# A change to a kernel

A Trainium2 kernel in raw Bass. Each change is traced through the code before it is run; then its result is given, and at the end why.

## The inputs

From the reference program:

~~~python
kernel_name = 'mk_seq_preln_d1_jaxref_r4_4bebd8'
~~~

The reference program's inputs, by name, type and shape:

~~~text
L0_attn_x: float32 [4, 2048, 256]
L0_attn_Wq: float32 [256, 128]
L0_attn_bq: float32 [128]
L0_attn_Wk: float32 [256, 128]
L0_attn_bk: float32 [128]
L0_attn_Wv: float32 [256, 128]
L0_attn_bv: float32 [128]
L0_attn_Wa: float32 [256, 1]
L0_attn_ba: float32 [1]
L0_attn_Wb: float32 [256, 1]
L0_attn_bb: float32 [1]
L0_attn_Wg: float32 [256, 128]
L0_attn_bg: float32 [128]
L0_attn_Wo: float32 [128, 256]
L0_attn_bo: float32 [256]
L0_ffn_gamma_x: float32 [256]
L0_ffn_gamma_slot: float32 [256]
L0_ffn_slot_embeds: float32 [8, 128, 256]
L0_ffn_w1: float32 [256, 1024]
L0_ffn_w2: float32 [1024, 256]
~~~

## The kernel

This version passes the check below. Parts that the changes do not touch are left out, as marked.

~~~python
import math
from contextlib import ExitStack
import concourse.bass as bass
import numpy as np
from concourse import mybir
F32 = mybir.dt.float32
F16 = mybir.dt.float16
ALU = mybir.AluOpType
ACT = mybir.ActivationFunctionType
AX = mybir.AxisListType
P = 128
B = 4
T = 2048
D = 256
C = 128
KD = D // P
NCH = T // P
# ... lines 18 to 25 left out
HS = E_SLOTS // 2
# ... lines 27 to 32 left out
PARTS3 = ((0, 0), (0, 1), (1, 0))
BS = 16
# ... lines 35 to 50 stand in the diff
    return np.concatenate([np.asarray(p, np.float32) for p in parts], axis=1)
def attention(nc, io, x1_dram, X_dram, M_dram, ident_m, ident16, seT, w1s, w2s, XT0):
    held = []
    with ExitStack() as ctx:
        def sb(name, shape, dt=F32):
            return ctx.enter_context(nc.sbuf_tensor(name, shape, dt))
        def two(name, shape, dt=F32):
            return [sb(f"{name}_{q}_", shape, dt) for q in range(2)]
# ... lines 59 to 61 left out
        const = sb("a_const", [P, CONSTW])
# ... lines 63 to 95 left out
        kh = two("kh", [P, B, C])
        khd = two("khd", [P, B, C])
        kT = sb("kT", [P, B, P])
# ... lines 99 to 112 stand in the diff
        U = sb("U", [P, B, C])
        UT = sb("UT", [P, B, P])
# ... lines 115 to 141 left out
        bank = [ctx.enter_context(nc.psum_tensor(f"a_bank{n}", [P, 512], F32)) for n in range(8)]
        by_batch = [k[:, :].rearrange("p (b t) -> p b t", b=B) for k in bank]
        def side(ap, l, right):
            return ap.rearrange("p (m two h) -> p m two h", two=2, h=1 << l)[:, :, right, :]
        def packed(ap, l):
            return ap.rearrange("p (m h) -> p m h", h=1 << l)
        def over_batches(ap, n=P):
            return ap.rearrange("p (a t) -> p a t", a=1).broadcast_to([P, B, n])
        consts_in, cols_in, pool_consts, dve_consts = (
            sem("consts_in"), sem("cols_in"), sem("pool_consts"), sem("dve_consts"))
        x_in = [sem(f"x_in{q}") for q in range(2)]
# ... lines 153 to 158 left out
        (M_out, Mrep_in, tmp_ok, col_ok, base_ok, Z0_ok, ZT_ps, ZT_ok, P1T_ps, P1T_ok, Z_ps, Z_ok) = map(sem, (
            "M_out Mrep_in tmp_ok col_ok base_ok Z0_ok ZT_ps ZT_ok P1T_ps P1T_ok Z_ps Z_ok").split())
# ... lines 161 to 173 left out
        def steps(eng, step, looped=NCH // 2 - 2):
# ... lines 175 to 181 left out
        def live(c):
            return not isinstance(c, int) or 0 <= c < NCH
        def later(c, first):
            return not isinstance(c, int) or c >= first
        def value(eng, v):
            return v if isinstance(v, int) else eng.snap(eng.to_reg(v))
        def x_arrived(c, q):
            return 8 * (c - q) + 16
        def bcast(v, n):
# ... lines 191 to 208 stand in the diff
                if later(c, 1):
                    sp.wait_ge(base_ok, used)
                sp.dma_start(Mrep[:, :, :, :].rearrange("p s b t -> p (s b t)"),
                             M_dram.rearrange("e (a s) b t -> e a (s b t)", a=1).broadcast_to([NBK, BS, BS * B * BS]))\
                    .then_inc(Mrep_in, 16)
            def store_x1(c):
                sp.wait_ge(x1_ok, c + 2)
                sp.dma_start(x1_dram[:, bass.ds(c * P, P), :].rearrange("b p d -> p b d"), x1[:, :, :])\
                    .then_inc(x1_out, 16)
            def store_high(c):
                n = value(sp, c + 1)
                sp.wait_ge(consts_in, N_CONSTS)
                sp.wait_ge(Xh_ok, n)
                sp.dma_start(X_dram[0, :, bass.ds(c * P, P), :].rearrange("b p d -> p b d"), Xh[:, :, :])\
                    .then_inc(X_out, 16)
# ... lines 224 to 229 left out
            def load_XT0(first, past):
                sp.wait_ge(X_out, 32 * past + 32)
# ... lines 232 to 238 stand in the diff
                (wkv[:, :, C:2 * C], io["L0_attn_Wv"].rearrange("(k p) n -> p k n", p=P)),
                (wkv[:, :, 2 * C:2 * C + 1], io["L0_attn_Wa"].rearrange("(k p) n -> p k n", p=P)),
                (wkv[:, :, 2 * C + 1:], io["L0_attn_Wb"].rearrange("(k p) n -> p k n", p=P)),
                (const[:, P:], io["const"][:, P:]),
# ... lines 243 to 249 stand in the diff
                (gs[:, :], bcast(io["L0_ffn_gamma_slot"], D)),
                (gx_col[:, :], io["L0_ffn_gamma_x"].rearrange("(k p) -> p k", p=P)),
                (w1_in, io["L0_ffn_w1"].rearrange("(k p) n -> p k n", p=P)),
                (w2_in, io["L0_ffn_w2"].rearrange("(f p) n -> p f n", p=P)),
            ):
                sp.dma_start(dst, src, allow_slow_non_contiguous=True).then_inc(mix_in, 16)
            def step(i, q):
# ... lines 257 to 275 stand in the diff
        def _(pool):
            pool.dma_start(bq[:, :], io["L0_attn_bq"].rearrange("(p n) -> p n", n=1),
# ... lines 278 to 284 left out
            pool.memset(P1T[:, :, :], 0.0).then_inc(pool_consts, 1)
            pool.wait_ge(pool_consts, 1)
# ... lines 287 to 305 left out
            def key_norms(c):
# ... lines 307 to 312 left out
            def spread_beta(c):
                pool.wait_ge(ab_ok, c + 1)
                if later(c, 1):
                    pool.wait_ge(gam_ok, c)
                pool.tensor_tensor(db[:, :, :], over_batches(ident), ab[:, :, 1:2].broadcast_to([P, B, P]), ALU.mult)\
                    .then_inc(db_ok, 1)
            def decayed_keys(c, q):
                pool.wait_ge(kT_ok, c + 1)
                pool.wait_ge(gbc_ok, c + 1)
                pool.tensor_tensor(kTg[q][:, :, :], kT[:, :, :], gbc[q][:, :, :], ALU.mult).then_inc(kTg_ok, 1)
            def decayed_queries(c, q):
                pool.wait_ge(q_ok, c + 1)
                pool.wait_ge(gbc_ok, c + 1)
                if later(c, 2):
                    pool.wait_ge(OT_ps, c - 1)
                pool.tensor_tensor(qTg[q][:, :, :], qT[q][:, :, :], gbc[q][:, :, :], ALU.mult).then_inc(qTg_ok, 1)
# ... lines 329 to 335 stand in the diff
                pool.tensor_tensor(
                    Z[q][:, :, :].rearrange("p b (e t) -> p b e t", t=BS),
                    Zc[:, :, :].rearrange("p b (a t) -> p b a t", a=1).broadcast_to([P, B, NBK, BS]),
                    const[:, C_BLOCK:C_BLOCK + P].rearrange("p (a e t) -> p a e t", a=1, t=BS)
                    .broadcast_to([P, B, NBK, BS]), ALU.mult).then_inc(Z0_ok, 1)
            def output_norm(c):
# ... lines 342 to 344 left out
                pool.tensor_tensor(shift2[:, :], pool_zeros[:, :], mv2[:, :, 0], ALU.subtract).then_inc(shift2_a, 1)
                pool.wait_ge(shift2_a, n)
# ... lines 347 to 370 stand in the diff
                pool.wait_ge(sq_ok, 1)
                pool.tensor_scalar(srn[:, :], sn2[:, :], NORM_EPS2, None, ALU.max).then_inc(sn_g, 1)
# ... lines 373 to 376 left out
        def _(dve):
            dve.memset(R[:, :, :], 0.0).then_inc(R_ok, 1)
            dve.sem_inc(x1_ok, 1)
            dve.sem_inc(Xl_ok, 1)
            dve.memset(zeros[:, :], 0.0).then_inc(dve_consts, 1)
            dve.wait_ge(dve_consts, 1)
            def statistics_in(c, q, b):
                if b == 0:
                    n = value(dve, x_arrived(c, q))
                    dve.wait_ge(dve_consts, 1)
                    dve.wait_ge(x_in[q], n)
# ... lines 388 to 390 left out
            def moments_in(c, b):
                if b == 0:
                    n = value(dve, c + 1)
                    dve.wait_ge(dve_consts, 1)
                    dve.wait_ge(stats_ok, n)
                    if later(c, 1):
                        m = value(dve, c)
                        dve.wait_ge(dve_consts, 1)
                        dve.wait_ge(shift_ok, m)
                last = dve.bn_aggr(mv[:, b, :], stats[:, b, :])
# ... lines 401 to 407 stand in the diff
            def biases(c, q, b):
                if b == KV_ORDER[0] and later(c, 2):
                    dve.wait_ge(X0_ok, c - 1)
# ... lines 411 to 435 stand in the diff
                    col = const[:, C_EYE:C_EYE + 1].rearrange("p (a t) -> p a t", a=1).broadcast_to([P, B, BS - 1])
                else:
                    dve.wait_ge(col_ok, s)
                    col = Zc[:, :, s:s + 1].broadcast_to([P, B, BS - 1 - s])
                dve.tensor_tensor(tmp[:, :, s + 1:], Mrep[:, s, :, s + 1:], col, ALU.mult).then_inc(tmp_ok, 1)
            def column(c, s):
# ... lines 442 to 448 left out
                dve.tensor_tensor(Zc[:, :, s + 1:], old, tmp[:, :, s + 1:], ALU.subtract).then_inc(col_ok, 1)
            def columns_done(c):
                dve.wait_ge(col_ok, BS - 1)
                dve.sem_clear(tmp_ok)
# ... lines 453 to 462 stand in the diff
            def next_state(c, q, b):
                if b == 0:
# ... lines 465 to 467 left out
                if b == B - 1:
                    last.then_inc(R_ok, 1)
            def weights(c, q):
                dve.wait_ge(sc_ps, c + 1)
                dve.tensor_tensor(PT[:, :, :], by_batch[1], gamb[q][:, :, :], ALU.mult).then_inc(PT_ok, 1)
            def gated(c, q):
                dve.wait_ge(OT_ps, c + 1)
                dve.tensor_tensor(OT[:, :, :], by_batch[2], gateT[q][:, :, :], ALU.mult).then_inc(OT_ok, 1)
            def residual(c, q):
                dve.wait_ge(xres_ok, c + 1)
# ... lines 478 to 480 left out
                for h in range(2):
                    hs = slice(2 * h, 2 * h + 2)
                    dve.wait_ge(y_ps, 2 * c + h + 1)
# ... lines 484 to 496 stand in the diff
                dve.wait_ge(stats2_ok, n)
                for b in range(B):
# ... lines 499 to 503 left out
            def variance(c):
                dve.wait_ge(guard_ok, c + 1)
                dve.tensor_tensor(var2[:, :], mv2[:, :, 1], guard[:, :], ALU.max).then_inc(var2_ok, 1)
            def low_part(c):
                dve.wait_ge(Xh_ok, c + 1)
                dve.tensor_tensor(Xl[:, :, :], xf[:, :, :], Xh[:, :, :], ALU.subtract).then_inc(Xl_ok, 1)
            def mixture_weights(step):
# ... lines 511 to 540 left out
            def slots_low():
                dve.wait_ge(slh_ok, 1)
                dve.tensor_tensor(sp_l[:, :, :], slots_g[:, :, :], sp_h[:, :, :], ALU.subtract).then_inc(sll_ok, 1)
            def prepare():
# ... lines 545 to 548 left out
                dve.tensor_copy(ident_m[:, :], ident).then_inc(dve_consts, 1)
                for w, w2 in ((wkv, wkv2), (wqg, wqg2)):
                    dve.tensor_scalar(w2[0][:, :, :], w[:, :, :], WSCALE, None, ALU.mult).then_inc(dve_consts, 1)
                for n, (w, w2) in enumerate(((wkv, wkv2), (wqg, wqg2))):
                    dve.wait_ge(dve_consts, 3 + n)
                    dve.scalar_tensor_tensor(w2[1][:, :, :], w[:, :, :], WSCALE, w2[0][:, :, :],
                                             ALU.mult, ALU.subtract).then_inc(dve_consts, 1)
# ... lines 556 to 626 stand in the diff
            for dst, src in (
                (wqg[:, :, 0:C], io["L0_attn_Wq"].rearrange("(k p) n -> p k n", p=P)),
                (wqg[:, :, C:], io["L0_attn_Wg"].rearrange("(k p) n -> p k n", p=P)),
# ... lines 630 to 637 left out
            act.wait_ge(pool_consts, 1)
            act.sem_inc(x1_out, 16)
# ... lines 640 to 645 stand in the diff
                    last = act.activation(xn[:, b, :], x[q][:, b, :], ACT.Identity, bias=shift[:, b:b + 1],
# ... lines 647 to 653 stand in the diff
                act.wait_ge(kv_ok, B * (c + 1))
                for b in range(B):
                    last = act.activation(junk[:, b, :], kvab[q][:, b, 0:C], ACT.Square, accum_out=kn2[:, b:b + 1])
                last.then_inc(kn_ok, 1)
            def decay_and_step(c, q):
                act.activation(ab[:, :, :], kvab[q][:, :, 2 * C:], ACT.Sigmoid).then_inc(ab_ok, 1)
            def queries(c, q):
                if later(c, 2):
                    act.wait_ge(qTg_ok, c - 1)
                act.wait_ge(q_ps, c + 1)
                act.activation(qT[q][:, :, :], by_batch[5], ACT.Identity, bias=bq[:, 0:1], scale=1.0 / WSCALE)\
                    .then_inc(q_ok, 1)
            def keys(c, q):
# ... lines 667 to 672 left out
            def gates(c, q):
                if later(c, 2):
                    act.wait_ge(OT_ok, c - 1)
                act.wait_ge(gate_ps, c + 1)
                act.activation(gateT[q][:, :, :], by_batch[6], ACT.Sigmoid, bias=bg[:, 0:1], scale=1.0 / WSCALE)\
                    .then_inc(gate_ok, 1)
            def turned_keys(c):
                act.wait_ge(kT_ps, c + 1)
                if later(c, 1):
                    act.wait_ge(kTg_ok, c)
                act.copy(kT[:, :, :], by_batch[5]).then_inc(kT_ok, 1)
            def decayed(c, q):
                act.wait_ge(kh_ok, c + 1)
                act.wait_ge(gam_ok, c + 1)
# ... lines 687 to 692 left out
            def turned_Z(c, n):
                l = LEVELS[n]
# ... lines 695 to 703 stand in the diff
            def updates(c):
                act.wait_ge(U_ps, c + 1)
                act.copy(U[:, :, :], by_batch[2]).then_inc(U_ok, 1)
            def turned_updates(c):
                act.wait_ge(UT_ps, c + 1)
                act.copy(UT[:, :, :], by_batch[2]).then_inc(UT_ok, 1)
            def normalised(c):
# ... lines 711 to 716 left out
            def high_part(c):
                act.wait_ge(xf_ok, c + 1)
                act.wait_ge(X_out, 32 * c + 32)
                act.copy(Xh[:, :, :], xf[:, :, :]).then_inc(Xh_ok, 1)
# ... lines 721 to 725 left out
            def turned_slots(es):
                for e in es:
                    act.wait_ge(seT_ps, e + 1)
                    act.copy(seT[:, :, :, e * P:(e + 1) * P].rearrange("q s k n -> q (s k) n"),
                             bank[4 + e % 4][:, 0:256].bitcast(F16).rearrange("q (s n) -> q s n", n=P))\
                        .then_inc(seT_ok, 1)
# ... lines 732 to 777 stand in the diff
        def _(pe):
            pe.wait_ge(ident_in, 16)
            pe.wait_ge(dve_consts, 1)
            pe.wait_ge(pool_consts, 1)
            def turn_x(c, h):
                pe.wait_ge(xn_ok, c + 1)
                if later(c, 1):
                    pe.wait_ge((kT_ok, M_ok)[h], c)
                for k in range(KD):
                    for b in range(2):
                        at = (k * 2 + b) * P
# ... lines 789 to 795 stand in the diff
                    pe.wait_ge(kv_ok, B * c + KV_AT[0] + 1)
# ... lines 797 to 804 left out
            def features(c, h, into, done):
                pe.wait_ge(kv_ok, B * c + KV_AT[into - 4] + 1)
# ... lines 807 to 815 left out
            def queries(c):
                features(c, 0, 5, q_ps)
            def gates(c):
                features(c, 1, 6, gate_ps)
            def spread_alpha(c):
                pe.wait_ge(ab_ok, c + 1)
                for b in range(B):
                    last = pe.transpose(by_batch[7][:, b, :], ab[:, b, 0:1].broadcast_to([P, P]), ident)
                last.then_inc(alpha_ps, 1)
            def turn_keys(c, q):
# ... lines 826 to 830 left out
            def system(c):
# ... lines 832 to 836 left out
            def turn_Z(c, q, n):
                if n == 0:
                    pe.wait_ge(Z0_ok, c + 1)
                if n > 0 or later(c, 1):
                    pe.wait_ge(Z_ok, NLV * c + n)
                for b in range(B):
                    last = pe.transpose(by_batch[3][:, b, :], Z[q][:, b, :], ident)
# ... lines 844 to 869 stand in the diff
            def updates(c, q):
                pe.wait_ge(Z_ok, NLV * (c + 1))
# ... lines 872 to 875 left out
            def turn_updates(c):
                pe.wait_ge(U_ok, c + 1)
                for b in range(B):
                    last = pe.transpose(by_batch[2][:, b, :], U[:, b, :], ident)
                last.then_inc(UT_ps, 1)
            def next_state(c, q):
                pe.wait_ge(khd_ok, c + 1)
                for b in range(B):
                    last = pe.matmul(by_batch[0][:, b, :], khd[q][:, b, :], U[:, b, :], start=True, stop=True)
                last.then_inc(R_ps, 1)
            def scores(c, q):
# ... lines 887 to 891 left out
            def heads(c, q):
# ... lines 893 to 898 left out
            def outputs(c, last_one):
# ... lines 900 to 907 left out
            def turn_slots(es):
                pe.wait_ge(sll_ok, 1)
                pe.wait_ge(dve_consts, 2)
                for e in es:
# ... lines 912 to 914 left out
                    for s, part in enumerate((sp_h, sp_l)):
                        for k in range(KD):
                            at = (s * KD + k) * P
                            last = pe.transpose(half16[:, at:at + P], part[:, e, k * P:(k + 1) * P], ident16[:, :])
                    last.then_inc(seT_ps, 1)
# ... lines 920 to 986 stand in the diff
            @clearing.gpsimd
# ... lines 988 to 1006 left out
def moe(nc, x1_dram, X_dram, ident, seT, w1s, w2s, XT, out):
    with ExitStack() as ctx:
        def sb(name, shape, dt=F32):
            return ctx.enter_context(nc.sbuf_tensor("m_" + name, shape, dt))
        def two(name, shape, dt=F32):
            return [sb(f"{name}{p}", shape, dt) for p in range(2)]
        def sem(name):
            return ctx.enter_context(nc.semaphore("m_" + name))
# ... lines 1015 to 1056 left out
        pc = sem("pool_consts")
# ... lines 1058 to 1066 left out
        HB = NT // 2
        block = ctx.enter_context(nc.Block())
        @block.sync
        def _(sp):
# ... lines 1071 to 1097 left out
            with sp.Fori(0, B - 1) as b:
                sp.wait_ge(cT_ps, 2 * b + 2)
                load_XT(b + 1)
                done = sp.snap(sp.to_reg((2 * b + 2) * HB + 2))
# ... lines 1102 to 1117 left out
        def _(dve):
# ... lines 1119 to 1124 left out
            with dve.Fori(0, B) as b:
# ... lines 1126 to 1164 left out
                def slots_low(v):
                    dve.wait_ge(sTh_ok, 2 * b + v + 1)
                    dve.tensor_tensor(sTl[:, :, :].rearrange("q k n -> q (k n)"), sT_bank[:, :],
                                      sTh[:, :, :].rearrange("q k n -> q (k n)"), ALU.subtract).then_inc(sTl_ok, 1)
# ... lines 1169 to 1254 left out
        def _(act):
# ... lines 1256 to 1259 left out
            with act.Fori(0, B) as b:
# ... lines 1261 to 1304 left out
                def weights(h, p):
# ... lines 1306 to 1366 left out
        def _(pe):
# ... lines 1368 to 1371 left out
            with pe.Fori(0, B) as b:
# ... lines 1373 to 1384 left out
                def turn_maxima(z):
                    pe.wait_ge(cm_ok, 2 * NT * b + nb + (z + 1) * NT)
                    for e in range(QS):
                        at = z * HS + e * P
# ... lines 1389 to 1425 left out
                def turn_slots(v):
# ... lines 1427 to 1520 left out
def build(nc, io, out):
    with ExitStack() as ctx:
# ... lines 1523 to 1525 left out
        def sb(name, shape, dt=F32):
            return ctx.enter_context(nc.sbuf_tensor(name, shape, dt))
# ... lines 1528 to 1538 left out
def kernel(**inputs):
# ... lines 1540 to 1544 left out
    arrays, io = {}, {}
    for name in _INS + ["const"]:
        a = _np.ascontiguousarray(constants() if name == "const" else inputs[name])
        arrays[f"in_{name}_dram"] = a
        io[name] = nc.dram_tensor(f"in_{name}_dram", a.shape, _mybir.dt.from_np(a.dtype), kind="ExternalInput").ap()
# ... lines 1550 to 1553 left out
~~~

## The check

Each version is built for the chip and then run in the instruction-level simulator with its race detector on. The run must end, and the outputs must be finite and agree with the reference within bounds. A version can fail by a data race, a semaphore race, a deadlock, NaN or inf, wrong values, a read of memory that it has not written, or a refusal by the build. The simulator fills memory that was never written with NaN and refuses most reads of bytes that still belong to an earlier tile.

## Change 1, to the kernel above

~~~diff
--- before.py
+++ after.py
@@ -35,16 +35,19 @@
 NBK = P // BS
 LEVELS = (4, 5, 6)
 NLV = len(LEVELS)
-KV_ORDER = (1, 0, 2, 3)
+HP = P // 2
+CUTS = LEVELS[:2]
+NCUT = len(CUTS)
+KV_ORDER = (2, 0, 3, 1)
 KV_AT = {b: n for n, b in enumerate(KV_ORDER)}
 KV_BANK = (7, 5, 6, 7)
 C_ID, C_BLOCK, C_MASK = 0, P, 2 * P
-C_EYE = P * (2 + NLV)
+C_EYE = P * (2 + NCUT)
 CONSTW = C_EYE + BS
 def constants():
     s, t = np.arange(P)[:, None], np.arange(P)[None, :]
     parts = [np.eye(P), s // BS == t // BS]
-    for l in LEVELS:
+    for l in CUTS:
         h = 1 << l
         parts.append((s // (2 * h) == t // (2 * h)) & (s // h % 2 == 0) & (t // h % 2 == 1))
     parts.append(s % BS == np.arange(BS)[None, :])
@@ -99,14 +102,15 @@
         kTg = two("kTg", [P, B, P])
         gamb = two("gamb", [P, B, P])
         gbc = two("gbc", [P, B, P])
-        M = sb("M", [P, B, P])
-        moff = two("moff", [P, NLV, B, P])
+        M = two("M", [P, B, P])
+        moff = two("moff", [P, NCUT, B, P])
         Mrep = sb("Mrep", [P, BS, B, BS])
         tmp = sb("tmp", [P, B, BS])
         Zc = sb("Zc", [P, B, BS])
         Z = two("Z", [P, B, P])
         ZT = sb("ZT", [P, B * P // 2])
-        P1T = sb("P1T", [P, NLV, B * P])
+        P1T = sb("P1T", [P, NCUT, B * P])
+        P1T_h = sb("P1T_h", [P, B * HP])
         X0 = sb("X0", [P, B, C])
         S = sb("S", [P, B, C])
         R = sb("R", [P, B, C])
@@ -191,18 +195,14 @@
             return v.rearrange("(a n) -> a n", a=1).broadcast_to([P, n])
         @block.sync
         def _(sp):
-            def load(c, q):
-                if later(c, 2):
-                    n = value(sp, c - 1)
-                    sp.wait_ge(xn_ok, n)
-                    sp.wait_ge(xres_ok, n)
-                sp.dma_start(x[q][:, :, :], io["L0_attn_x"][:, bass.ds(c * P, P), :].rearrange("b p d -> p b d"))\
-                    .then_inc(x_in[q], 16)
-            def blocks_out(c):
+            def load_first(c):
+                sp.dma_start(x[c][:, :, :], io["L0_attn_x"][:, c * P:(c + 1) * P, :].rearrange("b p d -> p b d"))\
+                    .then_inc(x_in[c], 16)
+            def blocks_out(c, q):
                 sp.wait_ge(M_ok, c + 1)
                 for e in range(NBK):
                     sp.dma_start(M_dram[e],
-                                 M[e * BS:(e + 1) * BS, :, e * BS:(e + 1) * BS]).then_inc(M_out, 16)
+                                 M[q][e * BS:(e + 1) * BS, :, e * BS:(e + 1) * BS]).then_inc(M_out, 16)
             def blocks_in(c):
                 out, used = value(sp, 16 * NBK * (c + 1)), value(sp, c)
                 sp.wait_ge(M_out, out)
@@ -232,7 +232,7 @@
                 for s in range(2):
                     sp.dma_start_transpose(XT0[:, s * KD:(s + 1) * KD, first * P:past * P],
                                            X_dram[s, 0, first * P:past * P, :]).then_inc(XT0_in, 16)
-            load(0, 0)
+            load_first(0)
             sp.dma_start(const[:, C_ID:C_ID + P], io["const"][:, C_ID:C_ID + P]).then_inc(ident_in, 16)
             for dst, src in (
                 (wkv[:, :, 0:C], io["L0_attn_Wk"].rearrange("(k p) n -> p k n", p=P)),
@@ -243,7 +243,7 @@
                 (bo[:, :], bcast(io["L0_attn_bo"], D)),
             ):
                 sp.dma_start(dst, src, allow_slow_non_contiguous=True).then_inc(consts_in, 16)
-            load(1, 1)
+            load_first(1)
             for dst, src in (
                 (slots_in, io["L0_ffn_slot_embeds"].rearrange("e p d -> p e d")),
                 (gx[:, :], bcast(io["L0_ffn_gamma_x"], D)),
@@ -257,19 +257,16 @@
                 if isinstance(i, int) and i == NCH - 1:
                     sp.wait_ge(slg_ok, 1)
                     load_XT0(0, NCH - 1)
-                if live(i + 3):
-                    blocks_out(i + 3)
+                if live(i):
+                    store_high(i)
                 if live(i + 1):
                     store_x1(i + 1)
+                if live(i + 3):
+                    blocks_out(i + 3, 1 - q)
+                    blocks_in(i + 3)
                 if live(i):
                     store_low(i)
-                if live(i + 3):
-                    blocks_in(i + 3)
-                if live(i + 1):
-                    store_high(i + 1)
-                if live(i + 5) and live(i + 3):
-                    load(i + 5, 1 - q)
-            steps(sp, step, looped=NCH // 2 - 3)
+            steps(sp, step)
             load_XT0(NCH - 1, NCH)
             sp.wait_ge(XT0_in, 64)
         @block.gpsimd
@@ -329,7 +326,7 @@
             def cut(c, q, n):
                 pool.wait_ge(M_ok, c + 1)
                 at = C_MASK + n * P
-                pool.tensor_tensor(moff[q][:, n], M[:, :, :], over_batches(const[:, at:at + P]), ALU.mult)\
+                pool.tensor_tensor(moff[q][:, n], M[q][:, :, :], over_batches(const[:, at:at + P]), ALU.mult)\
                     .then_inc(moff_ok, 1)
             def spread_blocks(c, q):
                 pool.wait_ge(base_ok, c + 1)
@@ -347,24 +344,23 @@
                 pool.tensor_tensor(shift2[:, :], shift2[:, :], rvar[:, :], ALU.mult).then_inc(shift2_ok, 1)
             def step(i, q):
                 r = 1 - q
+                if live(i + 2):
+                    decayed_keys(i + 2, q)
+                    cut(i + 2, q, 1)
+                    cut(i + 2, q, 0)
+                if live(i):
+                    output_norm(i)
                 if live(i + 4):
                     norm(i + 4)
                 if live(i + 3):
-                    decayed_queries(i + 3, r)
-                    cut(i + 3, r, 0)
-                    cut(i + 3, r, 1)
-                if live(i + 1):
-                    output_norm(i + 1)
-                if live(i + 3):
-                    decayed_keys(i + 3, r)
+                    spread_beta(i + 3)
+                    key_norms(i + 3)
+                if live(i + 2):
+                    spread_blocks(i + 2, q)
+                if live(i + 3):
                     residual(i + 3, r)
-                    cut(i + 3, r, 2)
-                if live(i + 4):
-                    key_norms(i + 4)
-                if live(i + 3):
-                    spread_blocks(i + 3, r)
-                if live(i + 4):
-                    spread_beta(i + 4)
+                if live(i + 2):
+                    decayed_queries(i + 2, q)
                 if isinstance(i, int) and i == -2:
                     slot_norms()
             def slot_norms():
@@ -401,7 +397,7 @@
                 if b == B - 1:
                     last.then_inc(mv_ok, 1)
             def turned_low(c, h):
-                dve.wait_ge(xhT_ok, 2 * c + 1 + h)
+                dve.wait_ge(xhT_ok, 2 * c + 2 - h)
                 hs = slice(2 * h, 2 * h + 2)
                 dve.tensor_tensor(xlT[:, :, hs, :], bank[5 + h][:, :].rearrange("p (k b t) -> p k b t", k=KD, b=2),
                                   xhT[:, :, hs, :], ALU.subtract).then_inc(xlT_ok, 1)
@@ -411,25 +407,28 @@
                 dve.wait_ge(kv_ps, B * c + KV_AT[b] + 1)
                 dve.scalar_tensor_tensor(kvab[q][:, b, :], bank[KV_BANK[b]][:, 0:KVW], 1.0 / WSCALE, bkv[:, :],
                                          ALU.mult, ALU.add).then_inc(kv_ok, 1)
-            def decays(c, q):
-                dve.wait_ge(alpha_ps, c + 1)
-                dve.wait_ge(db_ok, c + 1)
-                for b in range(B):
+            def decays(c, q, h):
+                if h == 0:
+                    dve.wait_ge(alpha_ps, c + 1)
+                    dve.wait_ge(db_ok, c + 1)
+                for b in range(2 * h, 2 * h + 2):
                     last = dve.tensor_tensor_scan(gamb[q][:, b, :], by_batch[7][:, b, :], db[:, b, :], 0.0,
                                                   ALU.mult, ALU.add)
-                last.then_inc(gam_ok, 1)
-            def decays_from_start(c, q):
-                for b in range(B):
+                if h == 1:
+                    last.then_inc(gam_ok, 1)
+            def decays_from_start(c, q, h):
+                for b in range(2 * h, 2 * h + 2):
                     last = dve.tensor_tensor_scan(gbc[q][:, b, :], by_batch[7][:, b, :], zeros[:, :], 1.0,
                                                   ALU.mult, ALU.add)
-                last.then_inc(gbc_ok, 1)
+                if h == 1:
+                    last.then_inc(gbc_ok, 1)
             def system(c, q):
                 dve.wait_ge(gam_ok, c + 1)
                 dve.wait_ge(kk_ps, c + 1)
-                if later(c, 1):
-                    dve.wait_ge(moff_ok, NLV * c)
-                    dve.wait_ge(M_out, 16 * NBK * c)
-                dve.tensor_tensor(M[:, :, :], by_batch[6], gamb[q][:, :, :], ALU.mult).then_inc(M_ok, 1)
+                if later(c, 2):
+                    dve.wait_ge(moff_ok, NCUT * (c - 1))
+                    dve.wait_ge(M_out, 16 * NBK * (c - 1))
+                dve.tensor_tensor(M[q][:, :, :], by_batch[6], gamb[q][:, :, :], ALU.mult).then_inc(M_ok, 1)
             def product(c, s):
                 if s == 0:
                     dve.wait_ge(Mrep_in, 16 * (c + 1))
@@ -453,10 +452,15 @@
                 dve.sem_clear(col_ok)
                 dve.sem_inc(base_ok, 1)
             def doubling(c, q, n):
-                l = LEVELS[n]
                 dve.wait_ge(Z_ps, NLV * c + n + 1)
-                Zr = side(Z[q][:, :, :].rearrange("p b t -> p (b t)"), l, 1)
-                dve.tensor_tensor(Zr, Zr, packed(bank[3][:, 0:B * P // 2], l), ALU.subtract).then_inc(Z_ok, 1)
+                if n < NCUT:
+                    l = CUTS[n]
+                    Zr = side(Z[q][:, :, :].rearrange("p b t -> p (b t)"), l, 1)
+                    dve.tensor_tensor(Zr, Zr, packed(bank[3][:, 0:B * HP], l), ALU.subtract).then_inc(Z_ok, 1)
+                else:
+                    Zr = Z[q][0:HP, :, HP:]
+                    dve.tensor_tensor(Zr, Zr, bank[3][0:HP, 0:B * HP].rearrange("p (b t) -> p b t", b=B),
+                                      ALU.subtract).then_inc(Z_ok, 1)
             def right_side(c, q):
                 dve.wait_ge(kr_ps, c + 1)
                 dve.tensor_tensor(X0[:, :, :], kvab[q][:, :, C:2 * C], by_batch[0], ALU.subtract).then_inc(X0_ok, 1)
@@ -484,13 +488,15 @@
                     last = dve.tensor_tensor(x1[:, hs, :], xres[q][:, hs, :],
                                              bank[h][:, :].rearrange("p (b d) -> p b d", b=2), ALU.add)
                 last.then_inc(x1_ok, 1)
-            def statistics(c):
-                n = value(dve, c + 2)
-                dve.wait_ge(dve_consts, 1)
-                dve.wait_ge(x1_ok, n)
-                for b in range(B):
+            def statistics(c, h):
+                if h == 0:
+                    n = value(dve, c + 2)
+                    dve.wait_ge(dve_consts, 1)
+                    dve.wait_ge(x1_ok, n)
+                for b in range(2 * h, 2 * h + 2):
                     last = dve.bn_stats(stats2[:, b, :], x1[:, b, :])
-                last.then_inc(stats2_ok, 1)
+                if h == 1:
+                    last.then_inc(stats2_ok, 1)
             def moments(c):
                 n = value(dve, c + 1)
                 dve.wait_ge(dve_consts, 1)
@@ -556,71 +562,86 @@
             def step(i, q):
                 r = 1 - q
                 at = i if isinstance(i, int) else None
+                if live(i + 3):
+                    biases(i + 3, r, 2)
                 if live(i + 4):
-                    for b in range(B):
-                        statistics_in(i + 4, q, b)
+                    statistics_in(i + 4, q, 0)
+                    statistics_in(i + 4, q, 1)
+                if live(i + 3):
+                    biases(i + 3, r, 0)
+                if live(i + 4):
+                    statistics_in(i + 4, q, 2)
+                    statistics_in(i + 4, q, 3)
                     for b in range(B):
                         moments_in(i + 4, b)
                 if at == -4:
                     prepare()
+                if at == -3:
+                    mixture_weights(1)
+                if live(i + 1):
+                    doubling(i + 1, r, 2)
+                if live(i + 3):
+                    biases(i + 3, r, 3)
                 if at == NCH - 4:
                     slots_scaled()
                 if at == NCH - 3:
                     slots_high()
-                if live(i + 3):
-                    decays(i + 3, r)
-                    system(i + 3, r)
+                    slots_low()
+                for s in range(BS - 1):
+                    if live(i + 2):
+                        product(i + 2, s)
+                    if live(i + 3) and s == 0:
+                        biases(i + 3, r, 1)
+                    if live(i + 1) and s == 8:
+                        weights(i + 1, r)
+                    if live(i + 1) and live(i + 2) and s == 13:
+                        next_state(i + 1, r, 2)
+                        next_state(i + 1, r, 3)
+                    if live(i + 2):
+                        column(i + 2, s)
+                    if live(i + 1) and live(i + 2) and s == 10:
+                        next_state(i + 1, r, 0)
+                        next_state(i + 1, r, 1)
+                    if live(i + 1) and s == 12:
+                        gated(i + 1, r)
                 if live(i + 2):
-                    doubling(i + 2, q, 0)
-                if live(i + 3):
-                    decays_from_start(i + 3, r)
+                    columns_done(i + 2)
+                if live(i + 3):
+                    decays(i + 3, r, 0)
+                    decays_from_start(i + 3, r, 0)
+                    decays(i + 3, r, 1)
                 if at == -3:
-                    mixture_weights(1)
+                    mixture_weights(2)
                 if at == -2:
                     mixture_weights(3)
                     mixture_weights(4)
-                if at == NCH - 3:
-                    slots_low()
                 if live(i + 1):
                     residual(i + 1, r)
+                if live(i + 3):
+                    system(i + 3, r)
+                if live(i + 1):
+                    statistics(i + 1, 0)
+                if live(i + 2):
+                    doubling(i + 2, q, 0)
+                if live(i + 3):
+                    decays_from_start(i + 3, r, 1)
+                if live(i + 1):
+                    statistics(i + 1, 1)
+                if live(i + 4):
+                    turned_low(i + 4, 1)
+                if live(i + 1):
+                    moments(i + 1)
+                if live(i + 4):
+                    turned_low(i + 4, 0)
+                if live(i + 1):
+                    variance(i + 1)
                 if live(i):
                     low_part(i)
-                if live(i + 1):
-                    statistics(i + 1)
                 if live(i + 2):
                     doubling(i + 2, q, 1)
-                if live(i + 4):
-                    turned_low(i + 4, 0)
-                if live(i + 1):
-                    moments(i + 1)
-                if at == -3:
-                    mixture_weights(2)
-                if live(i + 2):
                     right_side(i + 2, q)
-                if live(i + 1):
-                    variance(i + 1)
-                if live(i + 4):
-                    turned_low(i + 4, 1)
                 if at == -2:
                     mixture_weights(5)
-                if live(i + 2):
-                    doubling(i + 2, q, 2)
-                for s in range(BS - 1):
-                    if live(i + 3):
-                        product(i + 3, s)
-                    if live(i + 4) and s in (0, 3, 4, 8):
-                        biases(i + 4, q, {0: 1, 3: 0, 4: 2, 8: 3}[s])
-                    if live(i + 2) and s == 10:
-                        weights(i + 2, q)
-                    if live(i + 3):
-                        column(i + 3, s)
-                if live(i + 3):
-                    columns_done(i + 3)
-                if live(i + 2):
-                    if live(i + 3):
-                        for b in range(B):
-                            next_state(i + 2, q, b)
-                    gated(i + 2, q)
             steps(dve, step)
         @block.scalar
         def _(act):
@@ -640,6 +661,13 @@
             act.sem_inc(X_out, 32)
             act.wait_ge(dve_consts, 1)
             act.activation(table[:, :], zeros[:, 0:1], ACT.Sigmoid)
+            def load(c, q):
+                n = value(act, c - 1)
+                act.wait_ge(pool_consts, 1)
+                act.wait_ge(xn_ok, n)
+                act.wait_ge(xres_ok, n)
+                act.dma_start(x[q][:, :, :], io["L0_attn_x"][:, bass.ds(c * P, P), :].rearrange("b p d -> p b d"))\
+                    .then_inc(x_in[q], 16)
             def normalise(c, q):
                 act.wait_ge(shift_ok, c + 1)
                 for b in range(B):
@@ -647,7 +675,7 @@
                                           scale=rstd[:, b:b + 1])
                 last.then_inc(xn_ok, 1)
             def turned_x(c, h):
-                act.wait_ge(xnT_ps, 2 * c + 1 + h)
+                act.wait_ge(xnT_ps, 2 * c + 2 - h)
                 act.copy(xhT[:, :, 2 * h:2 * h + 2, :], bank[5 + h][:, :].rearrange("p (k b t) -> p k b t", k=KD, b=2))\
                     .then_inc(xhT_ok, 1)
             def key_norms(c, q):
@@ -695,9 +723,12 @@
                 act.wait_ge(ZT_ps, NLV * c + n + 1)
                 act.copy(packed(ZT[:, :], l), side(bank[3][:, :], l, 0)).then_inc(ZT_ok, 1)
             def products(c, n):
-                l = LEVELS[n]
                 act.wait_ge(P1T_ps, NLV * c + n + 1)
-                act.copy(side(P1T[:, n, :], l, 0), packed(bank[4][:, 0:B * P // 2], l)).then_inc(P1T_ok, 1)
+                if n < NCUT:
+                    l = CUTS[n]
+                    act.copy(side(P1T[:, n, :], l, 0), packed(bank[4][:, 0:B * HP], l)).then_inc(P1T_ok, 1)
+                else:
+                    act.copy(P1T_h[HP:, :], bank[4][HP:, 0:B * HP]).then_inc(P1T_ok, 1)
             def turned_state(c):
                 act.wait_ge(rt_ps, c + 1)
                 act.copy(S[:, :, :], by_batch[1]).then_inc(S_ok, 1)
@@ -732,46 +763,49 @@
             def step(i, q):
                 r = 1 - q
                 at = i if isinstance(i, int) else None
-                if live(i + 3) and live(i + 4):
-                    decayed(i + 3, r)
+                if live(i + 1):
+                    turned_state(i + 1)
+                    turned_Z(i + 1, 2)
+                    products(i + 1, 2)
+                if live(i):
+                    normalised(i)
+                if live(i + 3):
+                    decay_and_step(i + 3, r)
+                if live(i + 1):
+                    updates(i + 1)
+                if at == NCH - 2:
+                    turned_slots((0, 1))
+                if live(i + 1):
+                    turned_updates(i + 1)
+                if at == NCH - 2:
+                    turned_slots((2, 3, 4, 5, 6, 7))
+                if live(i + 3):
+                    key_norms(i + 3, r)
                 if live(i + 4):
                     normalise(i + 4, q)
+                if live(i + 3):
+                    queries(i + 3, r)
+                    keys(i + 3, r)
+                    gates(i + 3, r)
+                    turned_keys(i + 3)
+                if live(i):
+                    high_part(i)
+                if live(i + 2):
+                    turned_Z(i + 2, 0)
+                    products(i + 2, 0)
+                if live(i + 4):
+                    turned_x(i + 4, 1)
+                    turned_x(i + 4, 0)
+                if live(i + 5) and live(i + 3):
+                    load(i + 5, r)
                 if live(i + 2):
                     turned_Z(i + 2, 1)
                     products(i + 2, 1)
-                if live(i + 4):
-                    turned_x(i + 4, 0)
-                    turned_x(i + 4, 1)
-                if live(i + 2):
-                    turned_state(i + 2)
-                    turned_Z(i + 2, 2)
-                    products(i + 2, 2)
-                if live(i + 1):
-                    normalised(i + 1)
-                    high_part(i + 1)
-                if live(i + 2):
-                    updates(i + 2)
-                if at == NCH - 3:
-                    turned_slots((0, 1))
-                if live(i + 2):
-                    turned_updates(i + 2)
-                if at == NCH - 3:
-                    turned_slots((2, 3, 4, 5, 6, 7))
-                if live(i + 4):
-                    key_norms(i + 4, q)
-                    queries(i + 4, q)
-                    decay_and_step(i + 4, q)
-                    keys(i + 4, q)
-                    gates(i + 4, q)
-                if live(i + 3):
-                    turned_Z(i + 3, 0)
-                if live(i + 4):
-                    turned_keys(i + 4)
-                if live(i + 3):
-                    products(i + 3, 0)
+                if live(i + 3) and live(i + 4):
+                    decayed(i + 3, r)
                 if at == -3:
                     slot_norms()
-            steps(act, step)
+            steps(act, step, looped=NCH // 2 - 3)
             act.wait_ge(x1_out, 16 * NCH + 16)
             act.wait_ge(X_out, 32 * NCH + 32)
         @block.tensor
@@ -789,7 +823,7 @@
                         last = pe.transpose(bank[5 + h][:, at:at + P], xn[:, 2 * h + b, k * P:(k + 1) * P], ident)
                 last.then_inc(xnT_ps, 1)
             def keys_values(c, b):
-                pe.wait_ge(xlT_ok, 2 * c + 1 + b // 2)
+                pe.wait_ge(xlT_ok, 2 * c + 2 - b // 2)
                 if b == 0 and later(c, 1):
                     pe.wait_ge(gbc_ok, c)
                 if b == 3:
@@ -844,26 +878,37 @@
                 last.then_inc(ZT_ps, 1)
             def products(c, q, n):
                 pe.wait_ge(ZT_ok, NLV * c + n + 1)
-                pe.wait_ge(moff_ok, NLV * c + n + 1)
-                for b in range(B):
-                    bs = slice(b * P // 2, (b + 1) * P // 2)
-                    last = pe.matmul(bank[4][:, bs], moff[q][:, n, b, :], ZT[:, bs], start=True, stop=True)
+                if n < NCUT:
+                    pe.wait_ge(moff_ok, NCUT * c + NCUT - n)
+                else:
+                    pe.wait_ge(M_ok, c + 1)
+                for b in range(B):
+                    bs = slice(b * HP, (b + 1) * HP)
+                    if n < NCUT:
+                        last = pe.matmul(bank[4][:, bs], moff[q][:, n, b, :], ZT[:, bs], start=True, stop=True)
+                    else:
+                        last = pe.matmul(bank[4][:, bs], M[q][0:HP, b, :], ZT[0:HP, bs], start=True, stop=True)
                 last.then_inc(P1T_ps, 1)
             def doubling(c, q, n):
-                l = LEVELS[n]
                 pe.wait_ge(P1T_ok, NLV * c + n + 1)
                 for b in range(B):
-                    last = pe.matmul(packed(bank[3][:, b * P // 2:(b + 1) * P // 2], l),
-                                     P1T[:, n, b * P:(b + 1) * P], side(Z[q][:, b, :], l, 1), start=True, stop=True)
+                    bs = slice(b * HP, (b + 1) * HP)
+                    if n < NCUT:
+                        l = CUTS[n]
+                        last = pe.matmul(packed(bank[3][:, bs], l), P1T[:, n, b * P:(b + 1) * P],
+                                         side(Z[q][:, b, :], l, 1), start=True, stop=True)
+                    else:
+                        last = pe.matmul(bank[3][0:HP, bs], P1T_h[HP:, bs], Z[q][HP:, b, HP:],
+                                         start=True, stop=True)
                 last.then_inc(Z_ps, 1)
             def recall(c, q):
                 pe.wait_ge(kTg_ok, c + 1)
+                pe.wait_ge(x1_ok, c + 1)
+                pe.wait_ge(R_ok, c + 1)
                 for b in range(B):
                     last = pe.matmul(by_batch[0][:, b, :], kTg[q][:, b, :], R[:, b, :], start=True, stop=True)
                 last.then_inc(kr_ps, 1)
             def turn_state(c):
-                pe.wait_ge(x1_ok, c + 1)
-                pe.wait_ge(R_ok, c + 1)
                 for b in range(B):
                     last = pe.transpose(by_batch[1][:, b, :], R[:, b, :], ident)
                 last.then_inc(rt_ps, 1)
@@ -920,67 +965,68 @@
             def step(i, q):
                 r = 1 - q
                 at = i if isinstance(i, int) else None
+                if live(i + 1):
+                    products(i + 1, r, 2)
+                if live(i + 3):
+                    keys_values(i + 3, 3)
+                if live(i + 1):
+                    doubling(i + 1, r, 2)
+                if live(i + 3):
+                    keys_values(i + 3, 1)
+                if live(i + 1):
+                    updates(i + 1, r)
+                if at == NCH - 2:
+                    turn_slots((0, 1))
+                if live(i + 3):
+                    spread_alpha(i + 3)
+                if live(i + 1):
+                    turn_updates(i + 1)
+                    if live(i + 2):
+                        next_state(i + 1, r)
+                if at == NCH - 2:
+                    turn_slots((2, 3, 4, 5))
+                if live(i + 1):
+                    scores(i + 1, r)
+                if at == NCH - 2:
+                    turn_slots((6, 7))
+                if live(i + 3):
+                    queries(i + 3)
+                if live(i + 1):
+                    heads(i + 1, r)
+                if live(i + 3):
+                    gates(i + 3)
+                    turn_keys(i + 3, r)
+                if live(i + 1):
+                    outputs(i + 1, at == NCH - 2)
+                if live(i + 2):
+                    turn_Z(i + 2, q, 0)
+                if live(i + 3):
+                    system(i + 3)
+                if live(i + 2):
+                    products(i + 2, q, 0)
+                if at == -4:
+                    pe.wait_ge(dve_consts, 1)
+                if live(i + 4):
+                    turn_x(i + 4, 1)
+                if live(i + 2):
+                    doubling(i + 2, q, 0)
+                if live(i + 4):
+                    turn_x(i + 4, 0)
+                if live(i + 2):
+                    turn_Z(i + 2, q, 1)
+                    recall(i + 2, q)
+                    products(i + 2, q, 1)
                 if at == -4:
                     pe.wait_ge(dve_consts, 6)
                     pe.wait_ge(consts_in, N_CONSTS)
-                if live(i + 1):
-                    outputs(i + 1, at == NCH - 2)
-                if live(i + 2):
-                    turn_Z(i + 2, q, 1)
-                if live(i + 4):
-                    turn_x(i + 4, 0)
-                if live(i + 2):
-                    products(i + 2, q, 1)
-                if live(i + 4):
-                    turn_x(i + 4, 1)
-                if live(i + 2):
-                    turn_state(i + 2)
-                    doubling(i + 2, q, 1)
-                    recall(i + 2, q)
-                    turn_Z(i + 2, q, 2)
-                if live(i + 4):
-                    keys_values(i + 4, 1)
-                if live(i + 2):
-                    products(i + 2, q, 2)
-                if live(i + 4):
-                    keys_values(i + 4, 0)
-                if live(i + 2):
-                    doubling(i + 2, q, 2)
                 if live(i + 4):
                     keys_values(i + 4, 2)
                 if live(i + 2):
-                    updates(i + 2, q)
-                if at == NCH - 3:
-                    turn_slots((0, 1))
+                    doubling(i + 2, q, 1)
+                    turn_state(i + 2)
+                    turn_Z(i + 2, q, 2)
                 if live(i + 4):
-                    keys_values(i + 4, 3)
-                if live(i + 2):
-                    turn_updates(i + 2)
-                    if live(i + 3):
-                        next_state(i + 2, q)
-                if at == NCH - 3:
-                    turn_slots((2, 3, 4, 5))
-                if live(i + 2):
-                    scores(i + 2, q)
-                if at == NCH - 3:
-                    turn_slots((6, 7))
-                if live(i + 4):
-                    queries(i + 4)
-                if live(i + 2):
-                    heads(i + 2, q)
-                if live(i + 4):
-                    gates(i + 4)
-                if live(i + 3):
-                    turn_Z(i + 3, r, 0)
-                if live(i + 4):
-                    turn_keys(i + 4, q)
-                    spread_alpha(i + 4)
-                if live(i + 3):
-                    products(i + 3, r, 0)
-                if live(i + 4):
-                    system(i + 4)
-                if live(i + 3):
-                    doubling(i + 3, r, 0)
+                    keys_values(i + 4, 0)
             steps(pe, step)
         work.close()
         with nc.Block() as clearing:
~~~

### Trace

1. Inventory, in diff order.
 - Constants: two masks (`CUTS`) instead of three; `KV_ORDER` becomes (2, 0, 3, 1).
 - Buffers: `M` doubled, `moff` and `P1T` shrunk, `P1T_h` added.
 - SP: `load_first` for chunks 0 and 1, `blocks_out(c, q)`, stores reordered.
 - Pool: `cut` reads `M[q]`; chunks and order shift.
 - DVE: `turned_low` reversed, scans and statistics halved, `system` waits changed, `doubling` n=2 on partitions 0-63, columns moved one step later.
 - ACT: `load` moved here, `turned_x` reversed, `products` n=2 into `P1T_h`, the step reordered with `decay_and_step` ahead of `key_norms`.
 - PE: half-size products and doubling, `recall` takes over the `turn_state` waits, step reordered.

2. Space. `M` adds 4·128·4 = 2048 bytes per partition. `moff` loses one of three levels in each of two buffers, 4096 bytes. `P1T` loses 2048, `P1T_h` adds 1024, and the constants lose 512. The total shrinks.

3. Does the level-6 step have legal operands and written bytes? The product uses `M[q][0:HP, b, :]` and `ZT[0:HP, bs]`, both from partition 0, with K=64 and output [128, 64] in bank 4. ACT copies partitions 64-127 into `P1T_h[HP:, :]`. The next matmul uses `P1T_h[HP:, bs]` and `Z[q][HP:, b, HP:]`, both from partition 64, with output on partitions 0-63 of bank 3. DVE reads exactly those. Every byte read has a producer, and the algebra is Z00·M01·Z11.

4. Cut counts. Pool runs cut 1 and then cut 0, so `moff_ok` is 2c+1 and then 2c+2. PE waits `NCUT * c + NCUT - n`: 2c+2 for n=0 and 2c+1 for n=1. For c=0 these are 2 and 1; for c=7, 16 and 15; for c=15, 32 and 31. They match.

5. Can `system(c)` overwrite `M[q]` while PE still reads chunk c-2 for level 6? DVE runs `doubling(i + 1, r, 2)` before `system(i + 3, r)` in the same step. It waits on `Z_ps` from a PE matmul that needs `P1T_ok`, hence the finished product. The M read is covered, and `M_out` at 16·NBK·(c-1) covers the DMAs.

6. Key/value order. PE issues b=2 and 0 at the end of step i, then 3 and 1 at the start of the next; DVE biases in the order 2, 0, 3, 1. For chunk 0, `kv_ps` and `kv_ok` take 1, 2, 3, 4 for those batches. Bank 6 (b=2) is written after `xlT_ok` 2c+1, which is `turned_low(c, 1)`, the reader of bank 6. Bank 5 (b=1) waits for 2c+2. Bank 7 is guarded by `gbc_ok` and then by batch 0's bias. These close.

7. Loads. `x_in[0]` gets 16 from SP for chunk 0, and ACT issues chunk 2 after `xn_ok` and `xres_ok` reach 1. `x_arrived(2, 0)` is 32. The last load is i=10, chunk 15, where `x_arrived(15, 1)` is 128, the eighth transfer of 16. Counts agree.

8. Output stores. `high_part(c)` waits `X_out` at 32c+32. For c=0 that is the initial 32; for c=15 it is 512, after both stores of chunk 14. SP's `store_high(i)` needs only that ACT step. `store_low(i)` follows `blocks_in(i + 3)`, whose `base_ok` need comes from `columns_done(i + 2)` earlier in the same DVE step. No cycle is visible.

9. Is `decay_and_step` still behind its producer? Its printed body is the single line `act.activation(ab[:, :, :], kvab[q][:, :, 2 * C:], ACT.Sigmoid).then_inc(ab_ok, 1)`, with no wait. It reads all four batches of `kvab[q]`, written by DVE in `biases`. The wait it used to inherit is `act.wait_ge(kv_ok, B * (c + 1))` inside `key_norms`. Formerly `key_norms(i + 4, q)` stood ahead of it. Now `decay_and_step(i + 3, r)` precedes `key_norms(i + 3, r)`, with updates and turned updates between them.

10. First trip, i=-3, c=0, r=0. The chunk i+1 and chunk i blocks before it are skipped. In step -4 ACT ran `normalise(0)`, `turned_x(0, 1)` and `turned_x(0, 0)`; the load is skipped because `live(-1)` is false, and `decayed` because chunk -1 is not live. ACT therefore reaches the Sigmoid immediately after copying `xhT`. Chunk 0's key/value matmuls must still wait for `turned_low` to raise `xlT_ok`, and the four biases come after those. No acquired semaphore covers even `kv_ok` = 1; four are needed.

11. Could a middle trip, i=4, c=7, be ordered transitively? Earlier ACT waits in the step are `rt_ps`, `ZT_ps` and `P1T_ps` for chunk 5. PE's `products(5, r, 2)` is issued before `keys_values(7, 3)` and `keys_values(7, 1)`, so its completion says nothing about those. `normalised(4)` has partly omitted lines, but its statistics come from `variance(4)` in DVE step 3. DVE's `biases(7, r, 1)` comes inside the step 4 columns. The last such trip, i=12, c=15, has the same order. No printed wait orders the read with the write.

12. Consequence. Separate engines synchronise only through semaphores, and unsynchronised access to the same memory is a hazard, as the Trainium skill's architecture page states. At chunk 0 the Sigmoid reads `kvab[0]` columns 256 and 257 while the DVE writes of those bytes are unordered with it. The bytes are also unwritten at that moment, so NaN through `ab` into the scans is a second symptom of the same fault.

13. Weighing. The half-size level, the key/value matmuls' bank guards, cut counts and load counts close. The removed cover for `kvab` fails on the first chunk under every schedule and recurs each chunk. With the race detector on, the unordered ACT read against the DVE bias writes is the expected first report; a report of NaN or of unwritten memory is the nearest alternative.

Verdict before the run: it fails with a data race (chance of passing: 4 in 100).

### Result

The version read memory that it had not written, or went out of bounds.

~~~text
RuntimeError: Attempt to read data for sbuf tensor kvab_0_ (id: 40) accessed memory that's uninitialized
~~~

## Trying a fix

Steps 9 and 10 found this fault. The message's `kvab_0_` is `kvab[0]`, the operand of the Sigmoid in `decay_and_step(0, 0)`, met before any bias write of chunk 0. A `kv_ok` wait inside that function supplies the lost order and keeps the new call order.

~~~diff
--- before.py
+++ after.py
@@ -685,4 +685,5 @@
                 last.then_inc(kn_ok, 1)
             def decay_and_step(c, q):
+                act.wait_ge(kv_ok, B * (c + 1))
                 act.activation(ab[:, :, :], kvab[q][:, :, 2 * C:], ACT.Sigmoid).then_inc(ab_ok, 1)
             def queries(c, q):
~~~

The wait asks for 4 at chunk 0 and 64 at chunk 15, so all four biases precede the Sigmoid. Batch 0's `gbc_ok` guard also protects reuse of `ab`. PE issues `keys_values(i + 3, 1)` before `updates(i + 1, r)`, and DVE's last bias comes at column 0, so no cycle is visible. A hidden race at another reordered place remains the main risk. Chance of passing: 88 in 100.

The patched version passed the check.

The run confirms that the patched version passes, within the simulator; it was not run on a chip. The patch cures the fault, since the Sigmoid now waits for all four biases of its chunk. The equal wait left in `key_norms` is redundant but harmless. Given up is any overlap of the last bias, `biases(i + 3, r, 1)`, with ACT's `updates(i + 1)` and `turned_updates(i + 1)`, which now queue behind the wait.

## Why change 1 failed

Before the change the order of one queue protected the Sigmoid: `key_norms(i + 4, q)` stood ahead of `decay_and_step(i + 4, q)`, so its wait covered both. The rule comes from the code and from the Trainium skill's architecture page: engines synchronise only through semaphores, so a wait that orders the write first has to stand somewhere ahead of the first reader on its queue, in the reader's own function or in an earlier one. A chip could be harmed too: the Sigmoid could take stale or arbitrary bytes into `ab`. That is not run.

The trace in hindsight. Steps 9 to 12 found the cause; step 13 chose the wrong class: "the unordered ACT read against the DVE bias writes is the expected first report". It assumed that the race report precedes the memory check without testing the order of events. Step 12 had already written that the bytes are "unwritten at that moment", and step 10 shows that no wait holds ACT back until the first write of `kvab[0]`. In the run the read came first, so there was no earlier write for it to race with. The check lists a read of unwritten memory as its own failure, and on the first trip that class ranked above a data race. Step 12's remark that NaN would pass through `ab` into the scans also did not come about, since the run stopped at the read. The counts in steps 4, 7 and 8 recount correctly: 2c+2 and 2c+1, 32 and 128, 512. The patched version changed none of them and passed.

To carry over. When a reordering puts a function without a wait ahead of the one whose wait covered both, trace its first trip: if nothing orders a first write of the buffer before the read, and the writer still has several steps to go, expect an uninitialised read before a race report.
